# Third GNN layer (segment-max messages): where the edge-weight term is formed, the schedule of the scan pipeline, and how early the one-hot tiles are built

A Trainium2 kernel in raw Bass, reviewed for correctness before it was run.

## The reference

~~~python
import numpy as np
import jax
import jax.numpy as jnp
def _softmax(x, axis=-1):
    return jax.nn.softmax(x, axis=axis)
def _gelu(x):
    return jax.nn.gelu(x, approximate=True)
def _silu(x):
    return jax.nn.silu(x)
def _sigmoid(x):
    return jax.nn.sigmoid(x)
def _layernorm(x, axis=-1, eps=1e-05):
    m = jnp.mean(x, axis=axis, keepdims=True)
    v = jnp.var(x, axis=axis, keepdims=True)
    return (x - m) / jnp.sqrt(v + eps)
def _scatter_add(tgt, idx, src, axis=0):
    return tgt.at[idx].add(src)
def _segment_sum(src, seg, n):
    return jax.ops.segment_sum(src, seg, n)
kernel_name = 'mk_gnn_resnorm_d4_gnn_r8_4e34e4'
def setup_inputs(seed: int=0):
    np.random.seed(seed)
    _w = jnp.asarray
    def _rec_inputs():
        import jax
        import jax.numpy as jnp
        _gk = jax.random.key(seed)
        x = -0.000202 + 1 * jax.random.normal(jax.random.fold_in(_gk, 1), (6250, 128), jnp.float32)
        _s = jax.random.randint(jax.random.fold_in(_gk, 2), (50000,), 0, 6250, jnp.int32)
        _d = jax.random.randint(jax.random.fold_in(_gk, 3), (50000,), 0, 6250, jnp.int32)
        _loop = jnp.arange(6250, dtype=jnp.int32)
        src = jnp.concatenate([_s, _d, _loop])
        dst = jnp.concatenate([_d, _s, _loop])
        _o = jnp.argsort(dst, stable=True)
        src = src[_o]
        dst = dst[_o]
        edge_type_2 = jax.random.randint(jax.random.fold_in(_gk, 13), (106250,), 0, 2, jnp.int32)
        edge_weight = jax.random.uniform(jax.random.fold_in(_gk, 14), (106250,), jnp.float32, 0.0, 1)
        return (x, src, dst, edge_type_2, edge_weight)
    x, src, dst, edge_type_2, edge_weight = _rec_inputs()
    def _L0_gnn_setup():
        import jax, jax.numpy as jnp
        import numpy as np
        N_NODES = 6250
        N_EDGES = 80000
        HIDDEN = 128
        LN_EPS = 1e-05
        key = jax.random.key(seed)
        k_h, k_e, k_w1, k_w2 = jax.random.split(key, 4)
        s = 1.0 / np.sqrt(HIDDEN)
        return {'h': jax.random.normal(k_h, (N_NODES, HIDDEN), dtype=jnp.float32), 'edge_index': jax.random.randint(k_e, (2, N_EDGES), 0, N_NODES, dtype=jnp.int32), 'W1': jax.random.normal(k_w1, (HIDDEN, HIDDEN), dtype=jnp.float32) * s, 'b1': jnp.zeros((HIDDEN,), dtype=jnp.float32), 'W2': jax.random.normal(k_w2, (HIDDEN, HIDDEN), dtype=jnp.float32) * s, 'b2': jnp.zeros((HIDDEN,), dtype=jnp.float32), 'eps': jnp.zeros((), dtype=jnp.float32), 'gamma': jnp.ones((HIDDEN,), dtype=jnp.float32), 'beta': jnp.zeros((HIDDEN,), dtype=jnp.float32)}
    _L0_gnn_all = _L0_gnn_setup()
    _L0_gnn_in = {k: v for k, v in _L0_gnn_all.items() if k in ('W1', 'b1', 'W2', 'b2', 'eps', 'gamma', 'beta')}
    del _L0_gnn_all
    def _L1_gnn_setup():
        import jax, jax.numpy as jnp
        import numpy as np
        N_NODES = 12500
        N_EDGES = 200000
        D_IN, D_HID, D_OUT = (128, 256, 128)
        def _l2norm(v, eps=1e-12):
            n = jnp.linalg.norm(v, axis=-1, keepdims=True)
            return v / jnp.maximum(n, eps)
        def _priv_conv(h, src, dst, n, Wl, bl, Wr, scale):
            xn = _l2norm(h)
            agg = jax.ops.segment_sum(xn[src], dst, num_segments=n)
            h_norm = jnp.linalg.norm(h, axis=-1, keepdims=True)
            out = _l2norm(agg) * h_norm * scale
            out = out @ Wl + bl + h @ Wr
            return _l2norm(out)
        key = jax.random.key(seed)
        ks = jax.random.split(key, 8)
        x = jax.random.normal(ks[0], (N_NODES, D_IN), dtype=jnp.float32)
        edge_index = jax.random.randint(ks[1], (2, N_EDGES), 0, N_NODES, dtype=jnp.int32)
        Wl0 = jax.random.normal(ks[2], (D_IN, D_HID), dtype=jnp.float32) * 0.05
        bl0 = jnp.zeros((D_HID,), dtype=jnp.float32)
        Wr0 = jax.random.normal(ks[3], (D_IN, D_HID), dtype=jnp.float32) * 0.05
        Wl1 = jax.random.normal(ks[4], (D_HID, D_OUT), dtype=jnp.float32) * 0.05
        bl1 = jnp.zeros((D_OUT,), dtype=jnp.float32)
        Wr1 = jax.random.normal(ks[5], (D_HID, D_OUT), dtype=jnp.float32) * 0.05
        scale0 = jnp.ones((), dtype=jnp.float32)
        scale1 = jnp.ones((), dtype=jnp.float32)
        return {'x': x, 'edge_index': edge_index, 'Wl0': Wl0, 'bl0': bl0, 'Wr0': Wr0, 'Wl1': Wl1, 'bl1': bl1, 'Wr1': Wr1, 'scale0': scale0, 'scale1': scale1}
    _L1_gnn_all = _L1_gnn_setup()
    _L1_gnn_in = {k: v for k, v in _L1_gnn_all.items() if k in ('Wl0', 'bl0', 'Wr0', 'Wl1', 'bl1', 'Wr1', 'scale0', 'scale1')}
    del _L1_gnn_all
    def _L2_gnn_setup():
        import jax, jax.numpy as jnp
        import numpy as np
        N_NODES = 6250
        N_EDGES = 100000
        HID = 128
        key = jax.random.key(seed)
        ks = jax.random.split(key, 10)
        s_msg = 1.0 / np.sqrt(2 * HID + 1)
        s_u1 = 1.0 / np.sqrt(2 * HID)
        s_u2 = 1.0 / np.sqrt(HID)
        return {'z': jax.random.normal(ks[0], (N_NODES, HID), dtype=jnp.float32), 'edge_weight': jax.random.uniform(ks[1], (N_EDGES,), dtype=jnp.float32), 'edge_src': jax.random.randint(ks[2], (N_EDGES,), 0, N_NODES), 'edge_dst': jax.random.randint(ks[3], (N_EDGES,), 0, N_NODES), 'Wm': jax.random.normal(ks[4], (2 * HID + 1, HID), dtype=jnp.float32) * s_msg, 'bm': jax.random.normal(ks[5], (HID,), dtype=jnp.float32) * s_msg, 'W1': jax.random.normal(ks[6], (2 * HID, HID), dtype=jnp.float32) * s_u1, 'b1': jax.random.normal(ks[7], (HID,), dtype=jnp.float32) * s_u1, 'W2': jax.random.normal(ks[8], (HID, HID), dtype=jnp.float32) * s_u2, 'b2': jax.random.normal(ks[9], (HID,), dtype=jnp.float32) * s_u2}
    _L2_gnn_all = _L2_gnn_setup()
    _L2_gnn_in = {k: v for k, v in _L2_gnn_all.items() if k in ('Wm', 'bm', 'W1', 'b1', 'W2', 'b2')}
    del _L2_gnn_all
    def _L3_gnn_setup():
        import jax, jax.numpy as jnp
        import numpy as np
        IN_DIM = 128
        OUT_DIM = 128
        N_NODES = 1250
        N_EDGES = 80000
        key = jax.random.key(seed)
        ks = jax.random.split(key, 9)
        X = jax.random.normal(ks[0], (N_NODES, IN_DIM), dtype=jnp.float32)
        edge_index = jax.random.randint(ks[1], (2, N_EDGES), 0, N_NODES, dtype=jnp.int64)
        edge_types = jax.random.randint(ks[2], (N_EDGES,), 0, 2, dtype=jnp.int64)
        s = 1.0 / np.sqrt(IN_DIM)
        W_data = jax.random.uniform(ks[3], (OUT_DIM, IN_DIM), minval=-s, maxval=s, dtype=jnp.float32)
        b_data = jax.random.uniform(ks[4], (OUT_DIM,), minval=-s, maxval=s, dtype=jnp.float32)
        W_control = jax.random.uniform(ks[5], (OUT_DIM, IN_DIM), minval=-s, maxval=s, dtype=jnp.float32)
        b_control = jax.random.uniform(ks[6], (OUT_DIM,), minval=-s, maxval=s, dtype=jnp.float32)
        W_self = jax.random.uniform(ks[7], (OUT_DIM, IN_DIM), minval=-s, maxval=s, dtype=jnp.float32)
        b_self = jax.random.uniform(ks[8], (OUT_DIM,), minval=-s, maxval=s, dtype=jnp.float32)
        return {'X': X, 'edge_index': edge_index, 'edge_types': edge_types, 'W_data': W_data, 'b_data': b_data, 'W_control': W_control, 'b_control': b_control, 'W_self': W_self, 'b_self': b_self}
    _L3_gnn_all = _L3_gnn_setup()
    _L3_gnn_in = {k: v for k, v in _L3_gnn_all.items() if k in ('W_data', 'b_data', 'W_control', 'b_control', 'W_self', 'b_self')}
    del _L3_gnn_all
    return {'x': x, 'src': src, 'dst': dst, 'edge_type_2': edge_type_2, 'edge_weight': edge_weight, 'L0_gnn_W1': _L0_gnn_in['W1'], 'L0_gnn_b1': _L0_gnn_in['b1'], 'L0_gnn_W2': _L0_gnn_in['W2'], 'L0_gnn_b2': _L0_gnn_in['b2'], 'L0_gnn_eps': _L0_gnn_in['eps'], 'L0_gnn_gamma': _L0_gnn_in['gamma'], 'L0_gnn_beta': _L0_gnn_in['beta'], 'L1_gnn_Wl0': _L1_gnn_in['Wl0'], 'L1_gnn_bl0': _L1_gnn_in['bl0'], 'L1_gnn_Wr0': _L1_gnn_in['Wr0'], 'L1_gnn_Wl1': _L1_gnn_in['Wl1'], 'L1_gnn_bl1': _L1_gnn_in['bl1'], 'L1_gnn_Wr1': _L1_gnn_in['Wr1'], 'L1_gnn_scale0': _L1_gnn_in['scale0'], 'L1_gnn_scale1': _L1_gnn_in['scale1'], 'L2_gnn_Wm': _L2_gnn_in['Wm'], 'L2_gnn_bm': _L2_gnn_in['bm'], 'L2_gnn_W1': _L2_gnn_in['W1'], 'L2_gnn_b1': _L2_gnn_in['b1'], 'L2_gnn_W2': _L2_gnn_in['W2'], 'L2_gnn_b2': _L2_gnn_in['b2'], 'L3_gnn_W_data': _L3_gnn_in['W_data'], 'L3_gnn_b_data': _L3_gnn_in['b_data'], 'L3_gnn_W_control': _L3_gnn_in['W_control'], 'L3_gnn_b_control': _L3_gnn_in['b_control'], 'L3_gnn_W_self': _L3_gnn_in['W_self'], 'L3_gnn_b_self': _L3_gnn_in['b_self']}
def reference(x, src, dst, edge_type_2, edge_weight, L0_gnn_W1, L0_gnn_b1, L0_gnn_W2, L0_gnn_b2, L0_gnn_eps, L0_gnn_gamma, L0_gnn_beta, L1_gnn_Wl0, L1_gnn_bl0, L1_gnn_Wr0, L1_gnn_Wl1, L1_gnn_bl1, L1_gnn_Wr1, L1_gnn_scale0, L1_gnn_scale1, L2_gnn_Wm, L2_gnn_bm, L2_gnn_W1, L2_gnn_b1, L2_gnn_W2, L2_gnn_b2, L3_gnn_W_data, L3_gnn_b_data, L3_gnn_W_control, L3_gnn_b_control, L3_gnn_W_self, L3_gnn_b_self):
    import jax
    import jax.numpy as jnp
    def _L0_gnn_ref(h, edge_index, W1, b1, W2, b2, eps, gamma, beta):
        import jax, jax.numpy as jnp
        import numpy as np
        N_NODES = 6250
        N_EDGES = 80000
        HIDDEN = 128
        LN_EPS = 1e-05
        src, dst = (edge_index[0], edge_index[1])
        agg = jax.ops.segment_sum(h[src], dst, num_segments=h.shape[0])
        z = (1.0 + eps) * h + agg
        z = jax.nn.relu(z @ W1.T + b1)
        h_conv = z @ W2.T + b2
        h_res = h_conv + h
        mu = jnp.mean(h_res, axis=-1, keepdims=True)
        var = jnp.var(h_res, axis=-1, keepdims=True)
        h_norm = (h_res - mu) * jax.lax.rsqrt(var + LN_EPS) * gamma + beta
        return jax.nn.relu(h_norm)
    def _L1_gnn_ref(x, edge_index, Wl0, bl0, Wr0, Wl1, bl1, Wr1, scale0, scale1):
        import jax, jax.numpy as jnp
        import numpy as np
        N_NODES = 12500
        N_EDGES = 200000
        D_IN, D_HID, D_OUT = (128, 256, 128)
        def _l2norm(v, eps=1e-12):
            n = jnp.linalg.norm(v, axis=-1, keepdims=True)
            return v / jnp.maximum(n, eps)
        def _priv_conv(h, src, dst, n, Wl, bl, Wr, scale):
            xn = _l2norm(h)
            agg = jax.ops.segment_sum(xn[src], dst, num_segments=n)
            h_norm = jnp.linalg.norm(h, axis=-1, keepdims=True)
            out = _l2norm(agg) * h_norm * scale
            out = out @ Wl + bl + h @ Wr
            return _l2norm(out)
        n = x.shape[0]
        loops = jnp.arange(n, dtype=edge_index.dtype)
        src = jnp.concatenate([edge_index[0], loops])
        dst = jnp.concatenate([edge_index[1], loops])
        h = _priv_conv(x, src, dst, n, Wl0, bl0, Wr0, scale0)
        h = jax.nn.relu(h)
        h = _priv_conv(h, src, dst, n, Wl1, bl1, Wr1, scale1)
        return h
    def _L2_gnn_ref(z, edge_weight, edge_src, edge_dst, Wm, bm, W1, b1, W2, b2):
        import jax, jax.numpy as jnp
        import numpy as np
        N_NODES = 6250
        N_EDGES = 100000
        HID = 128
        n, H = z.shape
        Wd, Ws, ww = (Wm[:H], Wm[H:2 * H], Wm[2 * H])
        msgs = z[edge_dst] @ Wd + z[edge_src] @ Ws + edge_weight[:, None] * ww[None, :] + bm
        agg = jax.ops.segment_max(msgs, edge_dst, num_segments=n)
        deg = jax.ops.segment_sum(jnp.ones_like(edge_weight), edge_dst, num_segments=n)
        agg = jnp.where(deg[:, None] > 0, agg, jnp.zeros((), dtype=z.dtype))
        W1a, W1b = (W1[:H], W1[H:])
        hidden = jax.nn.relu(z @ W1a + agg @ W1b + b1)
        return hidden @ W2 + b2
    def _L3_gnn_ref(X, edge_index, edge_types, W_data, b_data, W_control, b_control, W_self, b_self):
        import jax, jax.numpy as jnp
        import numpy as np
        IN_DIM = 128
        OUT_DIM = 128
        N_NODES = 1250
        N_EDGES = 80000
        src, dst = (edge_index[0], edge_index[1])
        Xs = X[src]
        m_data = Xs @ W_data.T + b_data
        m_ctrl = Xs @ W_control.T + b_control
        msg = jnp.where((edge_types == 0)[:, None], m_data, m_ctrl)
        agg = jax.ops.segment_sum(msg, dst, num_segments=X.shape[0])
        out = agg + (X @ W_self.T + b_self)
        return jax.nn.relu(out)
    edge_index = jnp.stack([src, dst])
    x = _layernorm(x + _L0_gnn_ref(x, edge_index, L0_gnn_W1, L0_gnn_b1, L0_gnn_W2, L0_gnn_b2, L0_gnn_eps, L0_gnn_gamma, L0_gnn_beta), axis=-1)
    x = _layernorm(x + _L1_gnn_ref(x, edge_index, L1_gnn_Wl0, L1_gnn_bl0, L1_gnn_Wr0, L1_gnn_Wl1, L1_gnn_bl1, L1_gnn_Wr1, L1_gnn_scale0, L1_gnn_scale1), axis=-1)
    x = _layernorm(x + _L2_gnn_ref(x, edge_weight, src, dst, L2_gnn_Wm, L2_gnn_bm, L2_gnn_W1, L2_gnn_b1, L2_gnn_W2, L2_gnn_b2), axis=-1)
    x = _layernorm(x + _L3_gnn_ref(x, edge_index, edge_type_2, L3_gnn_W_data, L3_gnn_b_data, L3_gnn_W_control, L3_gnn_b_control, L3_gnn_W_self, L3_gnn_b_self), axis=-1)
    return x
_drawn_inputs = setup_inputs
def setup_inputs(seed=0):
    import zlib
    import numpy as np
    out = dict(_drawn_inputs(seed))
    spreads = {'L0_gnn_b1': (0.0, 0.696),
     'L0_gnn_b2': (0.0, 0.363),
     'L0_gnn_gamma': (1.0, 0.2),
     'L0_gnn_beta': (0.0, 0.1),
     'L1_gnn_bl0': (0.0, 2.0),
     'L1_gnn_bl1': (0.0, 0.1)}
    factors = {'edge_weight': 8.0, 'L1_gnn_Wr0': 24.597, 'L3_gnn_b_self': 3.918, 'L1_gnn_Wl0': 12.572}
    for name, (base, spread) in spreads.items():
        noise = np.random.default_rng([zlib.crc32(name.encode()), seed]).standard_normal(out[name].shape)
        drawn = base * np.exp(spread * noise) if base else spread * noise
        out[name] = jnp.asarray(drawn.astype(out[name].dtype))
    for name, factor in factors.items():
        out[name] = (out[name] * factor).astype(out[name].dtype)
    return out
~~~

## The kernel before

This version passed the check below.

Parts that the change does not touch are left out, as marked.

~~~python
from contextlib import ExitStack
import numpy as np
import concourse.bass as bass
from concourse import mybir
F32 = mybir.dt.float32
BF16 = mybir.dt.bfloat16
I32 = mybir.dt.int32
AX_X = mybir.AxisListType.X
ALU = mybir.AluOpType
ACT = mybir.ActivationFunctionType
P = 128
H = 128
H2 = 256
N = 6250
E = 106250
NT = -(-N // P)
NP = NT * P
N_ET = -(-E // P)
STEPS = N_ET + NT - 1
SC = -(-STEPS // P)
ROWS = SC * P
LAG = NT - 1
RING = 64
SLOT = 264
UP = 136
AHEAD = RING - LAG
GROUPS = (8, 8, 8, 8, 8, 5, 4)
START = [sum(GROUPS[:g]) for g in range(len(GROUPS) + 1)]
NG = len(GROUPS)
GMAX = max(GROUPS)
OH_RING = 8
AGG_BANKS = 4
REGS = 8
NO_NODE = 8192
BIG = 3.3895313892515355e38
LN_EPS = 1e-5
NORM_EPS2 = 1e-24
assert START[-1] == NT and AHEAD > 0 and ROWS >= N_ET
MARGIN = 10
DONE_BY = [min(STEPS, -(-START[g + 1] * STEPS // NT) + MARGIN) for g in range(NG - 1)] + [STEPS]
NEWEST = [min(s, N_ET - 1, s * N_ET // STEPS + MARGIN) for s in range(STEPS)]
class Engine:
    def __init__(self, sem, eng, name):
        self.new_sem, self.eng, self.name = sem, eng, name
        self.waited = {}
        self.last = None
    def stage(self, stage):
        self.key = f"{self.name}_{stage}"
        self.sem, self.count = self.new_sem(self.key), 0
    def do(self, instruction):
        self.count += 1
        instruction.then_inc(self.sem, 1)
        self.last = (self.key, self.sem, self.count)
        return self.last
    def after(self, *points):
        for point in points:
            if point is None:
                continue
            key, sem, value = point
            if self.waited.get(key, 0) < value:
                self.waited[key] = value
                self.eng.wait_ge(sem, value)
class Loads:
    def __init__(self, sem, name):
        self.key, self.sem, self.count = name, sem(name), 0
    def add(self, instruction):
        self.count += 16
        instruction.then_inc(self.sem, 16)
        return (self.key, self.sem, self.count)
    @property
    def point(self):
        return (self.key, self.sem, self.count)
def build(nc, a, out):
    ctx = ExitStack()
    with ctx:
        def sb(name, shape, dt=F32):
            return ctx.enter_context(nc.sbuf_tensor(name, shape, dt))
        def dram(name, shape, dt=F32):
            return nc.dram_tensor(name, shape, dt, kind="Internal").ap()
        semaphores = {}
        def sem(name):
            if name not in semaphores:
                semaphores[name] = ctx.enter_context(nc.semaphore(name))
            return semaphores[name]
        pe, ve, ac, po, sp = engines = [Engine(sem, e, n) for e, n in (
            (nc.tensor, "pe"), (nc.vector, "ve"), (nc.scalar, "ac"), (nc.gpsimd, "po"), (nc.sync, "sp"))]
        V, A, T, G, S = nc.vector, nc.scalar, nc.tensor, nc.gpsimd, nc.sync
        for e in (pe, ve, ac):
            e.stage("prep")
        X = sb("x_nodes", [P, NT, H])
        ACC = sb("acc", [P, NT * SLOT])
        RG = sb("ring", [P, RING * SLOT])
        OH = sb("onehot", [P, OH_RING, P])
        LOC = sb("loc", [P, ROWS])
        LOCEND = sb("loc_end", [P, ROWS])
        SRC = sb("src_cols", [P, N_ET], I32)
        BASES = sb("bases", [2, ROWS], I32)
        CST = sb("consts", [P, 3 * P + SC + 1 + SC + NT])
        ZT = sb("zt", [P, GMAX * H2])
        HT = sb("ht", [P, GMAX * H2])
        JUNK = sb("junk", [P, 4, H2])
        MASK = sb("mask", [P, 2, 512], BF16)
        WROW = sb("w_row", [1, 2, 512])
        FLAG = sb("irregular", [1, 1], I32)
        one_eps = sb("one_plus_eps", [P, 1])
        ST = sb("bn_parts", [P, GMAX, 6])
        MV = sb("mean_var", [P, NT, 2])
        RSTD = sb("rstd", [P, NT])
        NMR = sb("neg_mean_rstd", [P, NT])
        SS = sb("sumsq", [P, 3, NT])
        NRM = sb("norms", [P, 3, NT])
        RN = sb("rnorms", [P, 3, NT])
        HN = sb("h_norm", [P, 2, NT])
        IDENT, SHIFT2 = CST[:, 0:P], CST[:, 0:2 * P]
        IOTA = CST[:, 2 * P:3 * P]
        STEPNO, BOUND = CST[:, 3 * P:3 * P + SC], CST[:, 3 * P + SC:3 * P + SC + 1]
        AT_MOST = CST[:, 3 * P + SC + 1:3 * P + 2 * SC + 1]
        END_BY = CST[:, 3 * P + 2 * SC + 1:]
        ACC3 = ACC[:, :].rearrange("p (t c) -> p t c", c=SLOT)
        AUX3 = ACC3[:, :, UP:UP + H]
        RG3 = RG[:, :].rearrange("p (t c) -> p t c", c=SLOT)
        bank = [ctx.enter_context(nc.psum_tensor(f"bank{b}", [P, 512], F32)) for b in range(8)]
        wload = Loads(sem, "load_weights")
        def weight(name, src, shape):
            w = sb(name, shape)
            wload.add(S.dma_start(w[:], src))
            return w
        def row(name, *srcs):
            n = sum(s.shape[-1] for s in srcs)
            w, at = sb(name, [P, n]), 0
            for s in srcs:
                k = s.shape[-1]
                wload.add(S.dma_start(w[:, at:at + k], s.to_broadcast([P, k])))
                at += k
            return w
        xload = Loads(sem, "load_x")
        iload = Loads(sem, "load_indices")
        iload.add(S.dma_start(SRC[:], a["src_cols"]))
        DROWS = ZT[:, 0:ROWS].bitcast(I32).rearrange("p (c e) -> p c e", e=P)
        dload = Loads(sem, "load_dst")
        dload.add(S.dma_start(CST[:], a["consts"]))
        dload.add(S.dma_start(DROWS, a["dst_rows"].rearrange("(c p) e -> p c e", p=P)))
        TYPE = HT[:, 0:N_ET].bitcast(I32)
        DPREV = ZT[:, ROWS:2 * ROWS].bitcast(I32)
        tload = Loads(sem, "load_type_prev")
        tload.add(S.dma_start(TYPE, a["type_cols"]))
        tload.add(S.dma_start(DPREV.rearrange("p (c e) -> p c e", e=P),
                              a["prev_rows"].rearrange("(c p) e -> p c e", p=P)))
        for g in range(NG):
            tiles = slice(START[g], START[g + 1])
            xload.add(S.dma_start(X[:, tiles, :], a["x"].rearrange("(t p) h -> p t h", p=P)[:, tiles, :]))
        w1t0 = weight("l0_w1t", a["l0_w1t"], [P, H])
        w2t0 = weight("l0_w2t", a["l0_w2t"], [P, H])
        b1_0 = weight("l0_b1", a["l0_b1"].rearrange("o p -> p o"), [P, 1])
        b2_0, gam, bet = row("l0_b2", a["l0_b2"]), row("l0_gamma", a["l0_gamma"]), row("l0_beta", a["l0_beta"])
        scal = row("scalars", a["l0_eps"], a["l1_scale0"], a["l1_scale1"])
        wl0 = weight("l1_wl0", a["l1_wl0"], [P, H2])
        wr0 = weight("l1_wr0", a["l1_wr0"], [P, H2])
        bl0, bl1 = row("l1_bl0", a["l1_bl0"]), row("l1_bl1", a["l1_bl1"])
        wl1 = weight("l1_wl1", a["l1_wl1"].rearrange("(k p) h -> p k h", p=P), [P, 2, H])
        wr1 = weight("l1_wr1", a["l1_wr1"].rearrange("(k p) h -> p k h", p=P), [P, 2, H])
        wms = weight("l2_wm", a["l2_wm"][0:2 * H, :].rearrange("(k p) h -> p k h", p=P), [P, 2, H])
        wmw = weight("l2_ww", a["l2_wm"][2 * H:2 * H + 1, :], [1, H])
        bm = row("l2_bm", a["l2_bm"])
        w1_2 = weight("l2_w1", a["l2_w1"].rearrange("(k p) h -> p k h", p=P), [P, 2, H])
        b1_2 = weight("l2_b1", a["l2_b1"].rearrange("o p -> p o"), [P, 1])
        w2_2 = weight("l2_w2", a["l2_w2"], [P, H])
        b2_2 = row("l2_b2", a["l2_b2"])
        wdc = sb("l3_wdc", [P, 2, H])
        wload.add(S.dma_start(wdc[:, 0, :], a["l3_wdt"]))
        wload.add(S.dma_start(wdc[:, 1, :], a["l3_wct"]))
        bdc = row("l3_bdc", a["l3_bd"], a["l3_bc"])
        wst = weight("l3_wst", a["l3_wst"], [P, H])
        bs = row("l3_bs", a["l3_bs"])
        eps_col = sb("ln_eps", [P, 1])
        eps_ready = ve.do(V.memset(eps_col[:], LN_EPS))
        tab = {"l0": a["x"], "l1a": dram("tab_l1a", [NP, H]), "l1b": dram("tab_l1b", [NP, H2]),
               "l2": dram("tab_l2", [NP, H]), "l3": dram("tab_l3", [2 * NP, H])}
        mask_dram = dram("scan_mask", [1, ROWS * P], BF16)
        src3_dram = dram("src_type_cols", [P, N_ET], I32)
        aux1_dram = dram("h1_wr1", [NP, H])
        gathered = [Loads(sem, f"gathered{k}") for k in range(AHEAD)]
        def gather(i, table, width, at=0):
            return gathered[i % AHEAD].add(G.indirect_dma_start(
                RG3[:, i % RING, at:at + width], None, table, bass.IndirectOffsetOnAxis(ap=SRC[:, i:i + 1], axis=0)))
        first = {}
        def first_gathers(upto):
            for i in range(len(first), upto):
                po.after(first.get(i - AHEAD))
                first[i] = gather(i, tab["l0"], H)
        po.after(iload.point)
        first_gathers(10)
        W = ACC[:, :]
        col = lambda at, n=1: W[:, at:at + n]
        FIRST, CMP, TK, CNT = col(0, SC), col(16, SC * P), col(8), col(9)
        BK, BKI, FL, CE = col(10), col(11).bitcast(I32), col(12), col(13)
        TKI = col(14).bitcast(I32)
# ... lines 198 to 200 left out
        KROW = col(2000, P)
        t = ve.do(V.tensor_scalar(KROW, IOTA, 1.0, float(P), ALU.add, ALU.mult))
        ve.after(t)
        for c in range(SC):
            t = ve.do(V.tensor_scalar(CMP[:, c * P:(c + 1) * P], KROW, FIRST[:, c:c + 1], None, ALU.is_gt))
        ones = sb("ones", [P, 1])
        t = ve.do(V.memset(ones[:], 1.0))
        pe.after(t, dload.point)
# ... lines 209 to 213 left out
        t = ve.do(V.tensor_copy(TKI, TK))
        po.after(t)
        rows_of = Loads(sem, "gather_boundary_rows")
        BROWS = col(2200, P).bitcast(I32)
        rows_of.add(G.indirect_dma_start(BROWS, None, a["dst_rows"], bass.IndirectOffsetOnAxis(ap=TKI, axis=0)))
        first_gathers(32)
        ve.after(rows_of.point)
        BROWF = col(2400, P)
# ... lines 222 to 229 left out
        FLI, CEI, BPI = col(15).bitcast(I32), col(2800).bitcast(I32), col(2801).bitcast(I32)
        BP = col(2802)
# ... lines 232 to 244 left out
        ROWB, ROWF, ROWC = col(3000, 2 * P), col(3300, 2 * P), col(3600, 2 * P)
# ... lines 246 to 248 left out
        NOTEMPTY, NSTEP, TEND, DIFF = col(3900, NT), col(3960, NT), col(4020, NT), col(4080, NT)
        ONEROW = col(4140, NT)
# ... lines 251 to 260 left out
        JS, IS, JC, SUB = col(4200, SC), col(4210, SC), col(4220, SC), col(4230, SC)
        ISUM = col(4240, SC)
        for c in range(SC):
            GE = col(4300 + 64 * c, NT)
# ... lines 265 to 271 left out
        ISF, ISI = col(5300, SC), col(5310, SC).bitcast(I32)
# ... lines 273 to 278 left out
        DCUR, DNXT = col(5400, ROWS).bitcast(I32), col(6300, ROWS).bitcast(I32)
# ... lines 280 to 285 left out
        EARLY, LATE, BAD = col(12840, SC), col(12850, NT), col(12900, 2)
# ... lines 287 to 293 left out
        BADSUM = col(12910)
# ... lines 295 to 300 left out
        SLI, SLF = col(5320, SC).bitcast(I32), col(5330, 2 * SC)
# ... lines 302 to 306 left out
        pe.do(T.transpose(bank[4][0:SC, 0:P], SLF[:, 0:SC], IDENT))
        t = pe.do(T.transpose(bank[4][0:SC, P:2 * P], SLF[:, SC:2 * SC], IDENT))
        ve.after(t)
        BROW2 = W[0:SC, 7200:7200 + 2 * P].bitcast(I32)
        t = ve.do(V.tensor_copy(BROW2, bank[4][0:SC, 0:2 * P]))
        sp.after(t)
        bases = Loads(sem, "move_bases")
        for n in range(2):
            bases.add(S.dma_start(BASES[n:n + 1, :], BROW2[:, n * P:(n + 1) * P]))
        ve.after(tload.point, iload.point)
        SRC3 = col(12000, N_ET).bitcast(I32)
        t = ve.do(V.scalar_tensor_tensor(SRC3, SRC[:], 2.0, TYPE, ALU.mult, ALU.add))
        sp.after(t)
        src3_stored = Loads(sem, "store_src3")
        src3_stored.add(S.dma_start(src3_dram, SRC3))
        NEQ = col(7500, ROWS)
        t = ve.do(V.tensor_tensor(NEQ, ZT[:, 0:ROWS].bitcast(I32), DPREV, ALU.not_equal))
        ve.after(t)
        t = ve.do(V.tensor_scalar(NEQ, NEQ, -2.0, 1.0, ALU.mult, ALU.add))
        ve.after(t)
        MASKV = col(8400, ROWS // 2).bitcast(BF16)
        t = ve.do(V.tensor_scalar(MASKV, NEQ, BIG, None, ALU.mult))
        sp.after(t)
        mask_stored = Loads(sem, "store_mask")
        mask_stored.add(S.dma_start(mask_dram.rearrange("o (c p e) -> (o p) c e", p=P, e=P),
                                    MASKV.rearrange("p (c e) -> p c e", e=P)))
        ve.after(step_rows.point)
        LC, LE = col(8900, ROWS), col(9800, ROWS)
        NE = col(10700, ROWS)
        for c in range(SC):
            ve.do(V.tensor_scalar(LC[:, c * P:(c + 1) * P], DCUR[:, c * P:(c + 1) * P], SUB[:, c:c + 1], None,
                                  ALU.subtract))
        t = ve.do(V.tensor_tensor(NE, DCUR, DNXT, ALU.not_equal))
        ve.after(t)
        t = ve.do(V.scalar_tensor_tensor(LE, LC, 1.0, NE, ALU.add, ALU.mult))
        ve.after(t)
        t = ve.do(V.tensor_scalar(LE, LE, -1.0, None, ALU.add))
        pe.after(t)
        for n, (v, dst) in enumerate(((LC, LOC), (LE, LOCEND))):
            for h in range(2):
                c0, c1 = (0, 4) if h == 0 else (4, SC)
                for c in range(c0, c1):
                    t = pe.do(T.transpose(bank[2 * n + h][:, (c - c0) * P:(c - c0 + 1) * P], v[:, c * P:(c + 1) * P], IDENT))
                ve.after(t)
                tables = ve.do(V.tensor_copy(dst[:, c0 * P:c1 * P], bank[2 * n + h][:, 0:(c1 - c0) * P]))
        regs = {e.name: [e.eng.alloc_register(f"{e.name}_base{q}") for q in range(REGS)] for e in (pe, ve)}
        def base(e, n, s, top):
            r = regs[e.name]
            if s % REGS == 0:
                e.after(bases.point)
                e.eng.load(r, BASES[n:n + 1, s:s + REGS])
            return e.eng.snap(r[s % REGS], min_val=0, max_val=top)
        class Steps:
            ADD_LAG = 2
            def __init__(self, regular, locs, cols, banks, tile_ready, acc_ready):
                self.regular, self.locs, self.cols, self.banks = regular, locs, cols, banks
                self.tile_ready, self.acc_ready = tile_ready, acc_ready
                self.product, self.added = {}, {}
                self.work, self.last_work = [], 0
            def node_work(self, stages):
                for g in range(NG):
                    room = DONE_BY[g + 1] - DONE_BY[g] if g + 1 < NG else 0
                    pace = max(1, min(4, room // len(stages)))
                    self.work += [(DONE_BY[g] if self.regular else STEPS, pace, stage, g) for stage in stages]
            def add(self, s):
                ve.after(self.product[s], self.acc_ready, self.added.get(s - 1))
                dst = ACC[:, bass.ds(base(ve, 1, s, (NT - 1) * SLOT), self.cols)]
                self.added[s] = ve.do(V.tensor_tensor(dst, dst, bank[self.banks[s % len(self.banks)]][:, 0:self.cols],
                                                      ALU.add))
            def step(self, s):
                ve.after(self.product.get(s - OH_RING))
                hot = ve.do(V.tensor_scalar(OH[:, s % OH_RING, :], IOTA, self.locs[:, s:s + 1], None, ALU.is_equal))
                if s >= self.ADD_LAG:
                    self.add(s - self.ADD_LAG)
                tile = RG[:, bass.ds(base(pe, 0, s, (RING - 1) * SLOT), self.cols)]
                newest = NEWEST[s] if self.regular else min(s, N_ET - 1)
                pe.after(hot, self.added.get(s - len(self.banks)), self.tile_ready[newest])
                self.product[s] = pe.do(T.matmul(bank[self.banks[s % len(self.banks)]][:, 0:self.cols],
                                                 OH[:, s % OH_RING, :], tile, start=True, stop=True))
                if self.work:
                    ready, pace, stage, g = self.work[0]
                    if s >= ready + self.ADD_LAG and s >= self.last_work + pace:
                        self.work.pop(0)
                        self.last_work = s
                        stage(g, self.added[DONE_BY[g] - 1])
            def finish(self):
                for s in range(STEPS - self.ADD_LAG, STEPS):
                    self.add(s)
                for _, _, stage, g in self.work:
                    stage(g, self.added[(DONE_BY[g] if self.regular else STEPS) - 1])
        gtiles = lambda g: range(START[g], START[g + 1])
        gslice = lambda g: slice(START[g], START[g + 1])
        wide = lambda ap, c: ap.rearrange("p (t c) -> p t c", c=c)
        spread = lambda bias, n, c: bias[:, 0:c].unsqueeze(1).to_broadcast([P, n, c])
        xt = lambda j: X[:, j, :]
        at = lambda w: lambda j: ACC3[:, j, 0:w]
        aux = lambda j: AUX3[:, j, :]
        NODE_BANKS = (4, 5, 6, 7)
        LOW, HIGH = (4, 5), (6, 7)
        table_rows = lambda t, g, k=1: t.rearrange("(t p k) c -> p t (k c)", p=P, k=k)[:, gslice(g), :]
        def parts(g, per):
            return [(b, q, min(per, GROUPS[g] - q)) for b, q in enumerate(range(0, GROUPS[g], per))]
        def transposes(pt, g, src, width, banks, *before):
            pe.after(*before)
            n = 0
            for j in gtiles(g):
                for b in range(width // P):
                    pt[g] = pe.do(T.transpose(bank[banks[n // 4]][:, (n % 4) * P:(n % 4 + 1) * P],
                                              src(j)[:, b * P:(b + 1) * P], IDENT))
                    n += 1
        def copy_out(pt, g, dst, width, banks, *before):
            ac.after(*before)
            for b, lo in enumerate(range(0, GROUPS[g] * width, 512)):
                m = min(512, GROUPS[g] * width - lo)
                pt[g] = ac.do(A.copy(dst[:, lo:lo + m], bank[banks[b]][:, 0:m]))
        def copy_out_aux(pt, g, banks, *before):
            ac.after(*before)
            for b, q, n in parts(g, 4):
                j = START[g] + q
                pt[g] = ac.do(A.copy(AUX3[:, j:j + n, :], wide(bank[banks[b]][:, 0:n * P], P)))
        def products(pt, g, lhsT, rhs, width, banks, *before):
            pe.after(*before)
            per = 512 // width
            for q in range(GROUPS[g]):
                left = lhsT(q)
                for k in range(len(rhs)):
                    pt[g] = pe.do(T.matmul(bank[banks[q // per]][:, (q % per) * width:(q % per + 1) * width], left[k], rhs[k],
                                           start=k == 0, stop=k == len(rhs) - 1))
        blocks = lambda buf, k=1: lambda q: [buf[:, (k * q + b) * P:(k * q + b + 1) * P] for b in range(k)]
        def layer_norm(src, dst, before, st, sd, iv, nm):
# ... lines 437 to 509 left out
        points = lambda names: [{} for _ in names.split()]
        def gather_pass(steps, table, width, arrived):
            for i in range(len(arrived), AHEAD - 1):
                arrived[i] = gather(i, table, width)
# ... lines 514 to 519 left out
        def program(regular):
# ... lines 521 to 622 left out
            rn, sc, tr, cp, mm, rl, ob, io, re, st, sd, iv, nm, xtr, xcp, tm, ts = points(
                "rn sc tr cp mm rl ob io re st sd iv nm xtr xcp tm ts")
            store_l2 = Store("l2")
            hw_load = [Loads(sem, f"load_h1wr1_{k}") for k in range(2)]
            R3 = wide(HT[:, 0:GMAX * H], H)
            O3 = wide(HT[:, GMAX * H:], H)
            r3 = lambda j: R3[:, j - max(x for x in START if x <= j), :]
            def second_load(g, _, rl=rl, nm=nm):
                sp.after(nm.get(g - 1))
                rl[g] = hw_load[g % 2].add(S.dma_start(R3[:, 0:GROUPS[g], :], table_rows(aux1_dram, g)))
            def second_bias(g, _, mm=mm, ob=ob, rl=rl):
# ... lines 634 to 637 left out
            def second_residual(g, _, io=io, re=re):
                ve.after(io[g])
                for j in gtiles(g):
                    re[g] = ve.do(V.scalar_tensor_tensor(r3(j), r3(j), RN[:, 1, j:j + 1], xt(j), ALU.mult, ALU.add))
            def message_parts(g, _, tm=tm, ts=ts):
                ve.after(tm[g], store_l2.pt.get(g - 1))
                for b, q, n in parts(g, 2):
                    j = START[g] + q
                    both = wide(bank[NODE_BANKS[b]][:, 0:n * H2], H2)
                    ve.do(V.tensor_tensor(ACC3[:, j:j + n, 0:H], both[:, :, 0:H], spread(bm, n, H), ALU.add))
                    ts[g] = ve.do(V.tensor_copy(O3[:, q:q + n, :], both[:, :, H:H2]))
                store_l2.put(g, table_rows(tab["l2"], g), O3[:, 0:GROUPS[g], :], ts[g])
            aux_blocks = lambda g: lambda q: [aux(START[g] + q)]
            arrived = {}
            steps = Steps(regular, LOC, H2, (0, 1, 2, 3), arrived, None)
            steps.node_work([
                *norms(0, at(H2), H2, lambda g, acc: acc, rn),
                lambda g, _, sc=sc, rn=rn: scale_acc(sc, g, H2, 1, rn[g]),
# ... lines 656 to 665 left out
                lambda g, _, tm=tm, xcp=xcp: products(tm, g, aux_blocks(g), [wms[:, :, :].rearrange("p k h -> p (k h)")], H2,
                                                      NODE_BANKS, xcp[g]),
                message_parts])
            gather_pass(steps, tab["l1b"], H2, arrived)
            steps.finish()
            next_stage("l2", *store_l2.points)
            CH = 4
            NCH = -(-N_ET // CH)
            TURN, BACK = 2, 3
            SCAN = [JUNK[:, 2 * k:2 * k + 2, :].rearrange("p a b -> p (a b)") for k in range(2)]
            acc0 = ve.do(V.memset(ACC3[:, :, H:H + 1], 0.0))
            ones_ready = ve.do(V.memset(RG3[:, :, H:H + 1], 1.0))
            chunk_loads = [Loads(sem, f"load_chunk_{k}") for k in range(2)]
            arrived, m_ready, turned, scanned, back, loaded = {}, {}, {}, {}, {}, {}
            tiles_of = lambda c: range(c * CH, min((c + 1) * CH, N_ET))
            steps = Steps(regular, LOCEND, H + 1, (0, 1), m_ready, acc0)
            def load_chunk(c):
                if c < NCH:
                    sp.after(scanned.get(c - 2))
                    cols = slice(c * 512, (c + 1) * 512)
                    chunk_loads[c % 2].add(S.dma_start(MASK[:, c % 2, :], mask_dram[0:1, cols].to_broadcast([P, 512])))
                    loaded[c] = chunk_loads[c % 2].add(S.dma_start(WROW[0:1, c % 2, :], a["w_row"][0:1, cols]))
            def turn(c):
                n = len(tiles_of(c))
                pe.after(scanned.get(c - 1), loaded[c])
                pe.do(T.matmul(bank[TURN][:, 0:n * P], wmw[0:1, :], WROW[0:1, c % 2, 0:n * P], start=True, stop=False))
                for q, i in enumerate(tiles_of(c)):
                    pe.after(arrived[i])
                    turned[c] = pe.do(T.matmul(bank[TURN][:, q * P:(q + 1) * P], RG3[:, i % RING, UP:UP + H], IDENT,
                                               start=False, stop=q == n - 1))
            def scan(c):
                n = len(tiles_of(c)) * P
                ve.after(turned[c], loaded[c], back.get(c - 2), scanned.get(c - 1))
                scanned[c] = ve.do(V.tensor_tensor_scan(SCAN[c % 2][:, 0:n], MASK[:, c % 2, 0:n], bank[TURN][:, 0:n],
                                                        SCAN[(c - 1) % 2][:, 511:512] if c else -BIG, ALU.min, ALU.max))
            def turn_back(c):
                n = len(tiles_of(c))
                pe.after(scanned[c], m_ready.get(c * CH - 1))
                for q in range(n):
                    back[c] = pe.do(T.transpose(bank[BACK][:, q * P:(q + 1) * P], SCAN[c % 2][:, q * P:(q + 1) * P], IDENT))
                ac.after(back[c], steps.product.get(c * CH + CH - 1 - AHEAD), ones_ready)
                slot = (c * CH) % RING
                t = ac.do(A.copy(RG3[:, slot:slot + n, 0:H], wide(bank[BACK][:, 0:n * P], P)))
                for i in tiles_of(c):
                    m_ready[i] = t
            hs, tr, cp, mm, re, m2, ob, st, sd, iv, nm, xtr, xcp, tm, ts = points(
                "hs tr cp mm re m2 ob st sd iv nm xtr xcp tm ts")
            store_l3 = Store("l3")
            def present(g, acc, hs=hs):
                ve.after(acc)
                for j in gtiles(g):
                    hs[g] = ve.do(V.tensor_scalar(at(H)(j), at(H)(j), ACC3[:, j, H:H + 1], None, ALU.mult))
            def max_first_product(g, _, cp=cp, mm=mm):
                pe.after(cp[g])
                for b, q, n in parts(g, 4):
                    o = bank[HIGH[b]][:, 0:n * P]
                    pe.do(T.matmul(o, w1_2[:, 0, :], AUX3[:, START[g] + q:START[g] + q + n, :], start=True, stop=False))
                    mm[g] = pe.do(T.matmul(o, w1_2[:, 1, :], ZT[:, q * P:(q + n) * P], start=False, stop=True))
            def max_residual(g, _, m2=m2, ob=ob):
                ve.after(m2[g])
# ... lines 726 to 731 left out
            def l3_table(g, _, tm=tm, ts=ts, m2=m2):
                ve.after(tm[g], m2[g], store_l3.pt.get(g - 1))
                o = wide(HT[:, :], H2)
                for b, q, n in parts(g, 2):
                    ts[g] = ve.do(V.tensor_tensor(o[:, q:q + n, :], wide(bank[NODE_BANKS[b]][:, 0:n * H2], H2),
                                                  spread(bdc, n, H2), ALU.add))
                store_l3.put(g, table_rows(tab["l3"], g, 2), o[:, 0:GROUPS[g], :], ts[g])
            steps.node_work([
                present,
                lambda g, _, tr=tr, hs=hs: transposes(tr, g, at(H), H, LOW, hs[g]),
                lambda g, _, tr=tr, cp=cp: copy_out(cp, g, ZT, H, LOW, tr[g]),
                max_first_product,
                lambda g, _, mm=mm, re=re: (ac.after(store_l3.pt.get(g - 1)), relu_bias(mm, re, b1_2)(g, _)),
                lambda g, _, m2=m2, re=re: products(m2, g, blocks(HT), [w2_2[:]], H, LOW, re[g]),
                max_residual,
                *layer_norm(at(H), xt, ob, st, sd, iv, nm),
                lambda g, _, xtr=xtr, nm=nm: transposes(xtr, g, xt, H, HIGH, nm[g]),
                lambda g, _, xtr=xtr, xcp=xcp: copy_out_aux(xcp, g, HIGH, xtr[g]),
                lambda g, _, tm=tm, xcp=xcp: products(tm, g, aux_blocks(g), [wdc[:, :, :].rearrange("p k h -> p (k h)")], H2,
                                                      NODE_BANKS, xcp[g]),
                l3_table])
            load_chunk(0)
            load_chunk(1)
            for i in range(AHEAD):
                arrived[i] = gather(i, tab["l2"], H, UP)
            done = 0
            for c in range(NCH + 3):
                if c < NCH:
                    turn(c)
                    scan(c)
                    load_chunk(c + 2)
                if 1 <= c <= NCH:
                    turn_back(c - 1)
                while done < STEPS and (NEWEST[done] if regular else min(done, N_ET - 1)) < (c - 1) * CH - CH or (
                        done < STEPS and c == NCH + 2):
                    steps.step(done)
                    done += 1
                if c < NCH:
                    for i in range((c * CH) + AHEAD, min((c + 1) * CH + AHEAD, N_ET)):
                        po.after(turned[c])
                        arrived[i] = gather(i, tab["l2"], H, UP)
            src3_load = Loads(sem, "load_src3")
            sp.after(*[g.point for g in gathered])
            src3_load.add(S.dma_start(SRC[:], src3_dram))
            steps.finish()
            next_stage("l3", *store_l3.points, src3_load.point)
            sm, sa, re, st, sd, iv, nm = points("sm sa re st sd iv nm")
            store_out = Store("out")
            for g in range(NG):
                banks = (LOW, HIGH)[g % 2]
                products(sm, g, aux_blocks(g), [wst[:]], H, banks, sa.get(g - 2))
                ve.after(sm[g])
                for b, q, n in parts(g, 4):
                    j = START[g] + q
                    sa[g] = ve.do(V.tensor_tensor(ACC3[:, j:j + n, 0:H], wide(bank[banks[b]][:, 0:n * H], H),
                                                  spread(bs, n, H), ALU.add))
            def relational_residual(g, acc, re=re):
# ... lines 789 to 791 left out
            def result(g, _, nm=nm):
                full = min(START[g + 1], N // P)
                store_out.put(g, out[START[g] * P:full * P, :].rearrange("(t p) c -> p t c", p=P), X[:, START[g]:full, :],
                              nm[g])
                if full < START[g + 1]:
                    store_out.loads[g % 2].add(S.dma_start(out[full * P:N, :], X[0:N % P, NT - 1, :]))
            arrived = {}
            steps = Steps(regular, LOC, H, (0, 1, 2, 3), arrived, sa[NG - 1])
            steps.node_work([relational_residual, *layer_norm(at(H), xt, re, st, sd, iv, nm), result])
            gather_pass(steps, tab["l3"], H, arrived)
            steps.finish()
            sp.after(*store_out.points)
        for e in engines:
# ... lines 805 to 812 left out
        with nc.If(irregular == 0):
            restart()
            program(True)
        with nc.Else():
            restart()
            program(False)
def kernel(**k):
    import concourse.bacc as bacc
    from concourse.bass_utils import run_bass_kernel_spmd as run
    def padded(v, n, fill):
        v = np.asarray(v)
        return np.concatenate([v, np.full((n - v.shape[0],) + v.shape[1:], fill, v.dtype)])
    src, dst = np.asarray(k["src"]), np.asarray(k["dst"])
    tiles = lambda v: padded(v, N_ET * P, 0).reshape(N_ET, P).T
    edge_rows = lambda v: padded(v, ROWS * P, NO_NODE).reshape(ROWS, P)
    consts = np.zeros((P, 3 * P + 2 * SC + 1 + NT), np.float32)
    consts[:, 0:P] = np.eye(P)
    consts[:, P:2 * P] = np.eye(P, k=1)
    consts[:, 2 * P:3 * P] = np.arange(P)
    consts[:, 3 * P:3 * P + SC] = np.arange(SC)[None, :] * P + np.arange(P)[:, None]
    consts[:, 3 * P + SC] = P * (np.arange(P) + 1)
    never = float(2 * ROWS)
    consts[:, 3 * P + SC + 1:3 * P + 2 * SC + 1] = np.array(NEWEST + [never] * (ROWS - STEPS)).reshape(SC, P).T
    consts[:, 3 * P + 2 * SC + 1:] = [DONE_BY[START.index(t + 1) - 1] if t + 1 in START else never for t in range(NT)]
    r = lambda name: np.asarray(k[name]).reshape(1, -1)
    arrays = {
        "x": padded(k["x"], NP, 0), "src_cols": tiles(src), "type_cols": tiles(k["edge_type_2"]),
        "dst_rows": edge_rows(dst), "next_rows": edge_rows(dst[1:]),
        "prev_rows": edge_rows(np.concatenate([np.full(1, NO_NODE, dst.dtype), dst])),
        "w_row": padded(k["edge_weight"], -(-N_ET // 4) * 512, 0).reshape(1, -1), "consts": consts,
        "l0_w1t": k["L0_gnn_W1"].T, "l0_w2t": k["L0_gnn_W2"].T, "l0_b1": r("L0_gnn_b1"), "l0_b2": r("L0_gnn_b2"),
        "l0_gamma": r("L0_gnn_gamma"), "l0_beta": r("L0_gnn_beta"), "l0_eps": r("L0_gnn_eps"),
        "l1_scale0": r("L1_gnn_scale0"), "l1_scale1": r("L1_gnn_scale1"),
        "l1_wl0": k["L1_gnn_Wl0"], "l1_wr0": k["L1_gnn_Wr0"], "l1_wl1": k["L1_gnn_Wl1"], "l1_wr1": k["L1_gnn_Wr1"],
        "l1_bl0": r("L1_gnn_bl0"), "l1_bl1": r("L1_gnn_bl1"),
        "l2_wm": k["L2_gnn_Wm"], "l2_bm": r("L2_gnn_bm"), "l2_w1": k["L2_gnn_W1"], "l2_b1": r("L2_gnn_b1"),
        "l2_w2": k["L2_gnn_W2"], "l2_b2": r("L2_gnn_b2"),
        "l3_wdt": k["L3_gnn_W_data"].T, "l3_wct": k["L3_gnn_W_control"].T, "l3_wst": k["L3_gnn_W_self"].T,
        "l3_bd": r("L3_gnn_b_data"), "l3_bc": r("L3_gnn_b_control"), "l3_bs": r("L3_gnn_b_self"),
    }
    arrays = {n: np.ascontiguousarray(v) for n, v in arrays.items()}
    nc = bacc.Bacc("TRN2", target_bir_lowering=False, num_devices=1)
    a = {n: nc.dram_tensor(f"in_{n}", v.shape, mybir.dt.from_np(v.dtype), kind="ExternalInput").ap() for n, v in arrays.items()}
    out = nc.dram_tensor("out", (N, H), F32, kind="ExternalOutput").ap()
    build(nc, a, out)
    return run(nc, [{f"in_{n}": v for n, v in arrays.items()}], core_ids=[0]).results[0]["out"]
~~~

## The change

The edge-weight term of the third layer moves from a rank-one PE matmul to a fused VectorE multiply-add that updates the gathered rows in the ring in place, so the PE only has to transpose them. The weights become a resident `[P, N_ET]` table instead of rows loaded per chunk. The chunk loop is rearranged so that the next chunk's messages and two scatter steps fill the wait between a scan and its transpose back. In every layer the one-hot matrices are also built two steps ahead, so that the PE waits less on VectorE.

~~~diff
--- before.py
+++ after.py
@@ -99,9 +99,9 @@
         ZT = sb("zt", [P, GMAX * H2])
         HT = sb("ht", [P, GMAX * H2])
         JUNK = sb("junk", [P, 4, H2])
         MASK = sb("mask", [P, 2, 512], BF16)
-        WROW = sb("w_row", [1, 2, 512])
+        WEIGHT = sb("edge_weights", [P, N_ET])
         FLAG = sb("irregular", [1, 1], I32)
         one_eps = sb("one_plus_eps", [P, 1])
         ST = sb("bn_parts", [P, GMAX, 6])
         MV = sb("mean_var", [P, NT, 2])
@@ -159,9 +159,10 @@
         bl0, bl1 = row("l1_bl0", a["l1_bl0"]), row("l1_bl1", a["l1_bl1"])
         wl1 = weight("l1_wl1", a["l1_wl1"].rearrange("(k p) h -> p k h", p=P), [P, 2, H])
         wr1 = weight("l1_wr1", a["l1_wr1"].rearrange("(k p) h -> p k h", p=P), [P, 2, H])
         wms = weight("l2_wm", a["l2_wm"][0:2 * H, :].rearrange("(k p) h -> p k h", p=P), [P, 2, H])
-        wmw = weight("l2_ww", a["l2_wm"][2 * H:2 * H + 1, :], [1, H])
+        ww = row("l2_ww", a["l2_wm"][2 * H:2 * H + 1, :])
+        wload.add(S.dma_start(WEIGHT[:], a["weight_cols"]))
         bm = row("l2_bm", a["l2_bm"])
         w1_2 = weight("l2_w1", a["l2_w1"].rearrange("(k p) h -> p k h", p=P), [P, 2, H])
         b1_2 = weight("l2_b1", a["l2_b1"].rearrange("o p -> p o"), [P, 1])
         w2_2 = weight("l2_w2", a["l2_w2"], [P, H])
@@ -357,12 +358,13 @@
                 e.eng.load(r, BASES[n:n + 1, s:s + REGS])
             return e.eng.snap(r[s % REGS], min_val=0, max_val=top)
         class Steps:
             ADD_LAG = 2
+            HOT_AHEAD = 2
             def __init__(self, regular, locs, cols, banks, tile_ready, acc_ready):
                 self.regular, self.locs, self.cols, self.banks = regular, locs, cols, banks
                 self.tile_ready, self.acc_ready = tile_ready, acc_ready
-                self.product, self.added = {}, {}
+                self.product, self.added, self.hot = {}, {}, {}
                 self.work, self.last_work = [], 0
             def node_work(self, stages):
                 for g in range(NG):
                     room = DONE_BY[g + 1] - DONE_BY[g] if g + 1 < NG else 0
@@ -372,16 +374,20 @@
                 ve.after(self.product[s], self.acc_ready, self.added.get(s - 1))
                 dst = ACC[:, bass.ds(base(ve, 1, s, (NT - 1) * SLOT), self.cols)]
                 self.added[s] = ve.do(V.tensor_tensor(dst, dst, bank[self.banks[s % len(self.banks)]][:, 0:self.cols],
                                                       ALU.add))
+            def one_hots(self, upto):
+                for s in range(len(self.hot), min(upto, STEPS)):
+                    ve.after(self.product.get(s - OH_RING))
+                    self.hot[s] = ve.do(V.tensor_scalar(OH[:, s % OH_RING, :], IOTA, self.locs[:, s:s + 1], None,
+                                                        ALU.is_equal))
             def step(self, s):
-                ve.after(self.product.get(s - OH_RING))
-                hot = ve.do(V.tensor_scalar(OH[:, s % OH_RING, :], IOTA, self.locs[:, s:s + 1], None, ALU.is_equal))
+                self.one_hots(s + 1 + self.HOT_AHEAD)
                 if s >= self.ADD_LAG:
                     self.add(s - self.ADD_LAG)
                 tile = RG[:, bass.ds(base(pe, 0, s, (RING - 1) * SLOT), self.cols)]
                 newest = NEWEST[s] if self.regular else min(s, N_ET - 1)
-                pe.after(hot, self.added.get(s - len(self.banks)), self.tile_ready[newest])
+                pe.after(self.hot[s], self.added.get(s - len(self.banks)), self.tile_ready[newest])
                 self.product[s] = pe.do(T.matmul(bank[self.banks[s % len(self.banks)]][:, 0:self.cols],
                                                  OH[:, s % OH_RING, :], tile, start=True, stop=True))
                 if self.work:
                     ready, pace, stage, g = self.work[0]
@@ -674,26 +680,26 @@
             TURN, BACK = 2, 3
             SCAN = [JUNK[:, 2 * k:2 * k + 2, :].rearrange("p a b -> p (a b)") for k in range(2)]
             acc0 = ve.do(V.memset(ACC3[:, :, H:H + 1], 0.0))
             ones_ready = ve.do(V.memset(RG3[:, :, H:H + 1], 1.0))
-            chunk_loads = [Loads(sem, f"load_chunk_{k}") for k in range(2)]
-            arrived, m_ready, turned, scanned, back, loaded = {}, {}, {}, {}, {}, {}
+            mask_loads = [Loads(sem, f"load_mask_{k}") for k in range(2)]
+            arrived, messages, m_ready, turned, scanned, back, loaded = ({} for _ in range(7))
             tiles_of = lambda c: range(c * CH, min((c + 1) * CH, N_ET))
             steps = Steps(regular, LOCEND, H + 1, (0, 1), m_ready, acc0)
-            def load_chunk(c):
+            def load_mask(c):
                 if c < NCH:
                     sp.after(scanned.get(c - 2))
-                    cols = slice(c * 512, (c + 1) * 512)
-                    chunk_loads[c % 2].add(S.dma_start(MASK[:, c % 2, :], mask_dram[0:1, cols].to_broadcast([P, 512])))
-                    loaded[c] = chunk_loads[c % 2].add(S.dma_start(WROW[0:1, c % 2, :], a["w_row"][0:1, cols]))
+                    loaded[c] = mask_loads[c % 2].add(S.dma_start(
+                        MASK[:, c % 2, :], mask_dram[0:1, c * 512:(c + 1) * 512].to_broadcast([P, 512])))
+            def message(c):
+                for i in tiles_of(c):
+                    ve.after(arrived[i])
+                    rows = RG3[:, i % RING, UP:UP + H]
+                    messages[c] = ve.do(V.scalar_tensor_tensor(rows, ww[:], WEIGHT[:, i:i + 1], rows, ALU.mult, ALU.add))
             def turn(c):
-                n = len(tiles_of(c))
-                pe.after(scanned.get(c - 1), loaded[c])
-                pe.do(T.matmul(bank[TURN][:, 0:n * P], wmw[0:1, :], WROW[0:1, c % 2, 0:n * P], start=True, stop=False))
+                pe.after(messages[c], scanned.get(c - 1))
                 for q, i in enumerate(tiles_of(c)):
-                    pe.after(arrived[i])
-                    turned[c] = pe.do(T.matmul(bank[TURN][:, q * P:(q + 1) * P], RG3[:, i % RING, UP:UP + H], IDENT,
-                                               start=False, stop=q == n - 1))
+                    turned[c] = pe.do(T.transpose(bank[TURN][:, q * P:(q + 1) * P], RG3[:, i % RING, UP:UP + H], IDENT))
             def scan(c):
                 n = len(tiles_of(c)) * P
                 ve.after(turned[c], loaded[c], back.get(c - 2), scanned.get(c - 1))
                 scanned[c] = ve.do(V.tensor_tensor_scan(SCAN[c % 2][:, 0:n], MASK[:, c % 2, 0:n], bank[TURN][:, 0:n],
@@ -702,9 +708,10 @@
                 n = len(tiles_of(c))
                 pe.after(scanned[c], m_ready.get(c * CH - 1))
                 for q in range(n):
                     back[c] = pe.do(T.transpose(bank[BACK][:, q * P:(q + 1) * P], SCAN[c % 2][:, q * P:(q + 1) * P], IDENT))
-                ac.after(back[c], steps.product.get(c * CH + CH - 1 - AHEAD), ones_ready)
+                freeing = c * CH + CH - 1 - AHEAD
+                ac.after(back[c], steps.product[freeing] if freeing >= 0 else None, ones_ready)
                 slot = (c * CH) % RING
                 t = ac.do(A.copy(RG3[:, slot:slot + n, 0:H], wide(bank[BACK][:, 0:n * P], P)))
                 for i in tiles_of(c):
                     m_ready[i] = t
@@ -749,28 +756,34 @@
                 lambda g, _, xtr=xtr, xcp=xcp: copy_out_aux(xcp, g, HIGH, xtr[g]),
                 lambda g, _, tm=tm, xcp=xcp: products(tm, g, aux_blocks(g), [wdc[:, :, :].rearrange("p k h -> p (k h)")], H2,
                                                       NODE_BANKS, xcp[g]),
                 l3_table])
-            load_chunk(0)
-            load_chunk(1)
+            load_mask(0)
+            load_mask(1)
             for i in range(AHEAD):
                 arrived[i] = gather(i, tab["l2"], H, UP)
             done = 0
-            for c in range(NCH + 3):
-                if c < NCH:
-                    turn(c)
-                    scan(c)
-                    load_chunk(c + 2)
-                if 1 <= c <= NCH:
-                    turn_back(c - 1)
-                while done < STEPS and (NEWEST[done] if regular else min(done, N_ET - 1)) < (c - 1) * CH - CH or (
-                        done < STEPS and c == NCH + 2):
-                    steps.step(done)
-                    done += 1
-                if c < NCH:
-                    for i in range((c * CH) + AHEAD, min((c + 1) * CH + AHEAD, N_ET)):
-                        po.after(turned[c])
-                        arrived[i] = gather(i, tab["l2"], H, UP)
+            def steps_before(tile, most=STEPS):
+                nonlocal_done = done
+                end = min(STEPS, nonlocal_done + most)
+                while nonlocal_done < end and (NEWEST[nonlocal_done] if regular else min(nonlocal_done, N_ET - 1)) < tile:
+                    steps.step(nonlocal_done)
+                    nonlocal_done += 1
+                return nonlocal_done
+            message(0)
+            for c in range(NCH):
+                turn(c)
+                scan(c)
+                load_mask(c + 2)
+                if c + 1 < NCH:
+                    message(c + 1)
+                done = steps_before((c - 1) * CH, 2)
+                turn_back(c)
+                done = steps_before((c - 1) * CH)
+                for i in range(c * CH + AHEAD, min((c + 1) * CH + AHEAD, N_ET)):
+                    po.after(messages[c], turned.get((i - RING) // CH))
+                    arrived[i] = gather(i, tab["l2"], H, UP)
+            done = steps_before(N_ET)
             src3_load = Loads(sem, "load_src3")
             sp.after(*[g.point for g in gathered])
             src3_load.add(S.dma_start(SRC[:], src3_dram))
             steps.finish()
@@ -838,9 +851,9 @@
     arrays = {
         "x": padded(k["x"], NP, 0), "src_cols": tiles(src), "type_cols": tiles(k["edge_type_2"]),
         "dst_rows": edge_rows(dst), "next_rows": edge_rows(dst[1:]),
         "prev_rows": edge_rows(np.concatenate([np.full(1, NO_NODE, dst.dtype), dst])),
-        "w_row": padded(k["edge_weight"], -(-N_ET // 4) * 512, 0).reshape(1, -1), "consts": consts,
+        "weight_cols": tiles(k["edge_weight"]), "consts": consts,
         "l0_w1t": k["L0_gnn_W1"].T, "l0_w2t": k["L0_gnn_W2"].T, "l0_b1": r("L0_gnn_b1"), "l0_b2": r("L0_gnn_b2"),
         "l0_gamma": r("L0_gnn_gamma"), "l0_beta": r("L0_gnn_beta"), "l0_eps": r("L0_gnn_eps"),
         "l1_scale0": r("L1_gnn_scale0"), "l1_scale1": r("L1_gnn_scale1"),
         "l1_wl0": k["L1_gnn_Wl0"], "l1_wr0": k["L1_gnn_Wr0"], "l1_wl1": k["L1_gnn_Wl1"], "l1_wr1": k["L1_gnn_Wr1"],
~~~

## The check

The check is the build for the chip, then a run in the instruction-level simulator with its race detector on. The run must end, and the outputs must be finite and agree with the reference within bounds. The ways it can end:

A. it passes
B. a data race: two accesses to the same memory (SBUF, PSUM or DRAM) that nothing orders, a PSUM bank conflict among them
C. a semaphore race: a wait that different increments can meet, or an increment or clear that is not ordered with a wait and can change what the wait sees
D. deadlock or hang: instructions wait on each other for ever, whether the build finds the cycle, the simulator stops, or the run times out
E. NaN or inf turns up in an output or on the way
F. wrong values: finite, but they differ from the reference by more than the check allows
G. a read of memory that was never written or still holds another tile's data, or an access out of bounds
H. the build refuses the kernel: no space, an operand or instruction that the hardware rules do not allow, or a check of the builder such as low-precision accumulation
I. the chip stops the program with an error

## The review, before the run

Numbers used: NT = 49, N_ET = 831, STEPS = 879, RING = 64, AHEAD = 16, CH = 4, NCH = 208 (last chunk has three tiles).

**Ring columns UP:UP+H.** The gather writes them, `message` rewrites them, and `turn` reads them.
- `ve.after(arrived[i])` orders gather before message. `pe.after(messages[c], scanned.get(c-1))` orders message before transpose.
- The next gather into the slot waits on `turned.get((i - RING) // CH)`. For i = 4c+16..4c+19 this is chunk c-12, which holds tile i-64. For i < 64 the key is negative and there is nothing to wait for.
- `message(c + 1)` needs tiles 4c+4..4c+7, which were gathered in iteration c-3 or in the initial 16.

**Gather semaphores.** Gather i shares `gathered[i % 16]` with gather i-16. It waits on `messages[c]` with c = (i-16)//4, and VectorE has waited for `arrived[i-16]` before that point. No wait can be met by the later increment. All of 0..830 are issued, and VectorE waits on each before `src3_load` and the next stage.

**Ring columns 0:H (least trusted place).** `turn_back(c)` overwrites tiles up to 4c-61, whose last step is 4c-61+48 = 4c-13, exactly `freeing`.
- `steps.product[freeing]` is now a hard lookup. The previous iteration ended with `steps_before((c-2)*CH)`.
- NEWEST[s] <= s, so at least steps 0..4c-9 exist. At c = 4, step 3 is needed and 0..7 exist. At c = 207, step 815 is needed and the irregular path has reached 819.
- Steps emitted before `turn_back(c)` need only `m_ready` of tiles below 4(c-1), which is chunk c-2 or earlier. Final `steps_before(N_ET)` emits all steps, because NEWEST never exceeds 830.

**PSUM.**
- Bank TURN: rewritten after `scanned[c-1]`.
- Bank BACK: rewritten after `m_ready[4c-1]`, the ACT copy of the previous chunk.
- Banks 0 and 1: product s waits on `added[s-2]`, emitted in the same step.
- The fp32 transposes do not accumulate, so dropping the opening `start=True` matmul leaves no stale sum.

**SCAN and MASK.** Scan c waits on `back[c-2]`, `scanned[c-1]` and `loaded[c]`. Mask load c+2 waits on `scanned[c]`, and scan c has already waited for load c. The two semaphores count one load of 16 at a time. Columns reach 208*512 = 106496, inside ROWS*P = 114688.

**One-hot ring.** Step s builds up to hot[s+2], which reuses the slot of product[s-6]. That product is already emitted, so `.get(s - OH_RING)` finds it. The cap at STEPS keeps the column index within ROWS.

**Deadlock.** Every wait names a point returned by an instruction emitted earlier, and each engine runs in emission order. No cycle can form, including with the two steps placed before `turn_back`.

**Layout and numerics.** `tiles(edge_weight)` puts edge 128i+p at `[p, i]`, matching the gather rows. `scalar_tensor_tensor` gives ww*weight + rows elementwise in fp32, and in-place use has identical addresses. `T.transpose` yields the same `[h, edge]` layout as the former identity matmul. Padding uses weight 0 and source 0, so it is finite.

**Loads and space.** `ww` and `WEIGHT` are added to `wload` with the other weights, before any use of its total. The wait itself is in unshown code, but VectorE already uses `bm` and other rows from the same semaphore. SBUF changes by about -4096 + 3324 bytes per partition.

**Python.** Seven dictionaries are unpacked from seven. `steps_before` reads the current `done`, and each call's result is assigned back. Nothing visible still uses `WROW`, `wmw` or `w_row`.

What remains is unshown code that might have relied on the PE, rather than VectorE, seeing the gathers arrive. The stage change and the explicit `gathered` points cover that.

Chances: A 0.91, B 0.03, C 0.01, D 0.01, E 0.005, F 0.015, G 0.005, H 0.01, I 0.005.

Forecast: A

## The result

The version passed the check.

## Why

The version passed. By the code, the rewritten layer keeps one owner for each reused buffer, as follows.

**Gathered rows, ring columns `UP:UP+H`.** They now have three users in turn.
- `ve.after(arrived[i])` puts `message` behind the gather.
- `pe.after(messages[c], scanned.get(c - 1))` puts the transposes behind the in-place update.
- `po.after(messages[c], turned.get((i - RING) // CH))` puts the next gather behind both. For i = 4c+16..4c+19 the second key is c-12, the chunk that holds tile i-64.

The `messages[c]` wait also protects the semaphores. Gather i shares `gathered[i % AHEAD]` with gather i-16, and tile i-16 lies in chunk c, so VectorE has already taken that count. With only the `turned` wait on chunk c-12, gather i could add to a semaphore on which the wait for gather i-16 is still pending: a semaphore race (not run).

**Scanned rows, ring columns `0:H`.** `turn_back(c)` overwrites tiles up to 4c-61, which step 4c-61+48 = 4c-13 reads last. That is `freeing`.
- The previous trip ended with `steps_before` at bound 4c-8, and `NEWEST[s] <= s`, so steps 0..4c-9 are already emitted.
- The old `.get` would have skipped the wait silently if the step were missing, leaving a race. `steps.product[freeing]` would stop the build instead.
- `program(True)` and `program(False)` are both built, so this lookup held in both.

**One-hot ring.** Step s builds up to `hot[s + 2]`, which reuses the slot of `product[s - 6]`, already emitted. A `HOT_AHEAD` of 8 would ask for `product[s]` before it exists. `.get` would return None, and VectorE could overwrite a matrix the PE still needs (not run).

**Steps placed before `turn_back(c)`.** Their bound is `(c - 1) * CH`, so they need tiles no newer than 4c-5, copied back by chunk c-2 or earlier. With bound `(c + 1) * CH` a step could look up `m_ready` of chunk c before `turn_back(c)` fills it, and the build would fail with a missing key (not run). Every wait in the printed loop names an instruction emitted earlier, so these waits cannot form a cycle.

**PSUM.** Bank `TURN` is rewritten only after `scanned[c-1]`, and bank `BACK` only after the ACT copy named by `m_ready.get(c * CH - 1)`. The opening matmul with `start=True` is gone. The fp32 `T.transpose` calls overwrite on their own: `turn_back` already reused bank `BACK` that way in the version that passed.

**Values.** `rows` becomes `ww * weight + rows`. `tiles(edge_weight)` has the same `[p, i]` layout as `src_cols`, so each partition's scalar belongs to the edge gathered there. The transpose gives what the product with `IDENT` gave.

**Not settled.** A single run takes one branch of `nc.If(irregular == 0)`, and which one is not shown. The ordering of the other branch rests on the counting above. No run with a wait left out is shown, so the pass does not prove each wait necessary. Nothing shows whether the new schedule is faster.

## On a chip

No chip run is shown. The Trainium skill's VectorE page ("VectorE: DVE Perf Modes") warns that a high rate of semaphore increments from one engine can deadlock another on trn2, and this kernel attaches an increment to every instruction that goes through `Engine.do`; nothing shown says whether the simulator models that. Speed is open too: the skill's SBUF page says a VectorE instruction with two SBUF inputs, as `message` has, contends with GpSimd instructions that read SBUF.

## The review in hindsight

The forecast was right. The deciding step was the count on ring columns `0:H`. The review worked out that the last reader of the overwritten rows is step 4c-13, that this is exactly `freeing`, and that the steps up to 4c-9 are emitted by then, with checks at c = 4 and c = 207. The gather argument also decides: it showed that `turned.get((i - RING) // CH)` frees the slot and that `messages[c]` keeps a wait on a shared semaphore from being met by a later increment.

One step was thinner than the rest. "The fp32 transposes do not accumulate" was stated without a reason, and the PSUM page says this only of transposes of 1- or 2-byte elements. The code closes it: `turn_back` and the `transposes` helper both reuse banks with fp32 `T.transpose`, and the earlier version passed with them.

The review also did not point out that one run exercises only one of the two branches. That limits what the pass shows, but does not change the forecast.

## What to carry to other kernels

When work on a buffer moves from one engine to another, list again every wait that went through the old engine: here the gather's old wait on `turned[c]` also kept two DMAs from being in flight on one semaphore, and the new wait on `messages[c]` keeps that (a wait on `turned[c]`, which now follows `messages[c]`, would keep it too, only later). When a loop is reordered, compute the last reader of each ring slot and check that its instruction is already emitted where the wait is written. A lookup with `.get` drops a missing wait silently; a plain index turns the same mistake into a build error.
